# A change to a kernel

A Trainium2 kernel in raw Bass. Each change is traced through the code before it is run; then its result is given, and at the end why.

## The inputs

From the reference program:

~~~python
kernel_name = 'mk_adaln_ffn_d1_seqx_r2_e0f863'
~~~

The reference program's inputs, by name, type and shape:

~~~text
x: float32 [16, 512, 512]
itok_B_0_2: int32 [16]
L0_cond_W1: float32 [512, 128]
L0_cond_b1: float32 [128]
L0_cond_v: float32 [128]
L0_ffn_ln_gamma: float32 [512]
L0_ffn_ln_beta: float32 [512]
L0_ffn_fc1_q: int32 [512, 2048]
L0_ffn_fc1_scales: float32 [4, 2048]
L0_ffn_fc1_bias: float32 [2048]
L0_ffn_fc2_q: int32 [2048, 512]
L0_ffn_fc2_scales: float32 [16, 512]
L0_ffn_fc2_bias: float32 [512]
~~~

## The kernel

This version passes the check below. Parts that the changes do not touch are left out, as marked.

~~~python
from contextlib import ExitStack
import concourse.bass as bass
from concourse import mybir
ALU = mybir.AluOpType
ACT = mybir.ActivationFunctionType
AX_X = mybir.AxisListType.X
F32 = mybir.dt.float32
F32R = mybir.dt.float32r
I32 = mybir.dt.int32
P = 128
Q = 32
NEG = -1e30
EPS = 1e-5
def build(nc, x, itok, cond_w, cond_b, cond_v, gamma, beta, fc1_q, fc1_s, fc1_b, fc2_q, fc2_s, fc2_b, out):
    B, S, D = x.shape
    F = fc1_q.shape[1]
    NJ = S // P
    ND = D // P
# ... lines 19 to 25 stand in the diff
    POOL_CONSTS = 7
    HALF = S // 2
    DVE_CONSTS = 16
    A_FIRST, A_STEPS = 41, 47
    with ExitStack() as ctx:
        def sb(name, shape, dt=F32):
            return ctx.enter_context(nc.sbuf_tensor(name, shape, dt))
# ... lines 33 to 45 stand in the diff
        hT_lo = sb("hT_lo", [P, ND, S], F32R)
        xt = [sb(f"x{p}", [P, NJ, D]) for p in range(2)]
        scratch = sb("scratch", [P, NJ * SLOT])
        with ExitStack() as early:
            x_cols = [early.enter_context(nc.sbuf_tensor(f"x_cols{s}", [P, S], F32)) for s in range(ND)]
        xs_hi = [sb(f"xs_hi{i}", [P, D], F32R) for i in range(2)]
        xs_lo = [sb(f"xs_lo{i}", [P, D], F32R) for i in range(2)]
        with ExitStack() as shared:
            h_cols = shared.enter_context(nc.sbuf_tensor("h_cols", [P, NJ * ND, P], F32))
        h_f = [h_cols[:, i * NJ:(i + 1) * NJ, :].rearrange("p j n -> p (j n)") for i in range(2)]
# ... lines 56 to 60 left out
        y_f = [sb(f"y_f{i}", [P, S]) for i in range(2)]
        y_hi = [sb(f"y_hi{i}", [P, S], F32R) for i in range(2)]
        y_lo = [sb(f"y_lo{i}", [P, S], F32R) for i in range(2)]
# ... lines 64 to 73 left out
        ones = sb("ones", [P, Q])
        vec_rows = sb("vec_rows", [NROWS, P])
        vec_cols = sb("vec_cols", [P, NROWS])
        gam = vec_cols[:, 0:ND]
        bet = vec_cols[:, ND:2 * ND]
# ... lines 79 to 84 stand in the diff
        is1 = sb("is1", [P, B])
        row_i = sb("row_i", [P, NJ], I32)
        blk_i = sb("blk_i", [P, NJ], I32)
        blk_d = sb("blk_d", [P, NJ])
        part_i = sb("part_i", [P, 2], I32)
# ... lines 90 to 104 left out
        s_col = small()
        e_arg = small()
        m_sel = small()
        m_col = sb("m_col", [P, 1])
# ... lines 109 to 120 left out
        p_f = scratch[:, 2 * S:3 * S]
        c_f = scratch[:, 3 * S + Q:4 * S + Q]
        pooled = [scratch[:, J * D:(J + 1) * D] for J in range(NJ)]
        xt_rows = [scratch[:, s * S:(s + 1) * S] for s in range(ND)]
        wc_f = scratch[:, S:S + ND * P]
        def by_block(ap):
            return ap.rearrange("p (j n) -> p j n", j=NJ)
        def f32(ap):
            return ap.bitcast(F32)
        def bank(name):
            return ctx.enter_context(nc.psum_tensor(name, [P, 512], F32))
        z_ps = [bank(f"z_ps{r}") for r in range(NJ)]
        y_ps = [bank(f"y_ps{i}") for i in range(2)]
        a_ps = [bank(f"a_ps{i}") for i in range(2)]
        wc_in = sem("wc_in")
        rows_in = sem("rows_in")
        rows_tr = sem("rows_tr")
        cols_ready = sem("cols_ready")
# ... lines 139 to 149 left out
        w1_in = [sem(f"w1_in{g}") for g in range(ND)]
        w2_in = [sem(f"w2_in{g}") for g in range(ND)]
        w1_unit = {k0: sem(f"w1_unit{k0}") for k0, _ in UNITS1}
        w2_unit = {k0: sem(f"w2_unit{k0}") for k0, _ in UNITS2}
# ... lines 154 to 157 left out
        h_turned = sem("h_turned")
# ... lines 159 to 167 left out
        args_ready = sem("args_ready")
        exp_done = sem("exp_done")
# ... lines 170 to 173 left out
        xs_used = sem("xs_used")
# ... lines 175 to 184 left out
        bias_added = sem("bias_added")
        h_ready = sem("h_ready")
        h_tr = sem("h_tr")
# ... lines 188 to 243 stand in the diff
            return isinstance(b, int) and b == B - 1
        def xs_buffers(a, n):
            if is_first(a) and n >= 2:
                return y_hi[n - 2][:], y_lo[n - 2][:]
            return xs_hi[n % 2][:], xs_lo[n % 2][:]
        def first_xt(J):
            cols = slice(J * P, (J + 1) * P)
            return z_ps[J][:].rearrange("p (s n) -> p s n", s=ND), hT_hi[:, :, cols], hT_lo[:, :, cols]
        def xt_buffers(a, s):
            hi, lo = ((part_hi, part_lo), (coef, u_rows))[s % 2]
# ... lines 254 to 260 stand in the diff
        block = ctx.enter_context(nc.Block())
        @block.sync
        def _(sp):
            x_dram = x.rearrange("b (j p) d -> (b j) p d", p=P)
            out_dram = out.rearrange("b (j p) d -> (b j) p d", p=P)
            def load_x(a, p, blocks):
                for J in blocks:
                    sp.dma_start(xt[p][:, J, :], x_dram[bass.ds(a * NJ + J, 1), :, :].rearrange("a p d -> p (a d)")).then_inc(x_in[p][J], 16)
            x_split = x.rearrange("b (i q) d -> b q i d", q=Q)
            def load_columns(a):
                for s in range(ND):
                    for j in range(P // Q):
                        cols = slice(s * P + j * Q, s * P + (j + 1) * Q)
                        sp.dma_start(x_cols[s][j * Q:(j + 1) * Q, :].rearrange("q (i d) -> q i d", d=Q),
                                     x_split[bass.ds(a, 1), :, :, cols].rearrange("a q i d -> q (a i) d")).then_inc(cols_in[s], 16)
# ... lines 276 to 286 stand in the diff
                sp.dma_start(s2[:, rows, :], fc2_s[rows, :].rearrange("(o k) d -> o k d", o=1).to_broadcast([P, NG, D])).then_inc(w2_in[g], 16)
            load_x(0, 0, range(2))
            sp.dma_start(wc_f.rearrange("p (c a) -> p c a", c=ND), cond_w.rearrange("(c p) a -> p c a", p=P)).then_inc(wc_in, 16)
            sp.dma_start(tok_i[:], itok.rearrange("(o d) -> o d", o=1).to_broadcast([P, B])).then_inc(tok_in, 16)
# ... lines 291 to 293 left out
            sp.dma_start(b2h[:], fc2_b.rearrange("(o d) -> o d", o=1).to_broadcast([P, D])).then_inc(bias_in, 16)
            load_w1(1)
            load_x(1, 1, range(NJ))
            load_w2(1)
# ... lines 298 to 303 stand in the diff
                rows = scratch[:, 0:NJ * D].rearrange("p (n d) -> p n d", d=P)
                sp.wait_ge(h_ready, a * NJ + NJ)
                for i in range(P // Q):
                    for j in range(P // Q):
# ... lines 308 to 317 stand in the diff
                    sp.wait_ge(stored[J], b * 16)
                    sp.dma_start(xt[p][:, J, :], x_dram[bass.ds((b + 1) * NJ + J, 1), :, :].rearrange("a p d -> p (a d)")).then_inc(x_in[p][J], 16)
            turn(1, 0)
            turn(2, 1)
            with sp.Fori(1, B // 2 - 1) as i:
                turn(i * 2 + 1, 0)
# ... lines 324 to 331 left out
        def _(pool):
            done = [0]
            def link(ins):
                done[0] += 1
                ins.then_inc(pool_const, 1)
                pool.wait_ge(pool_const, done[0])
# ... lines 338 to 388 left out
            for n in range(NJ):
                hi, lo = xs_buffers(0, n)
                pool.wait_ge(xs_hi_done, n + 1)
                g.tensor_tensor(lo, xt[0][:, n, :], f32(hi), ALU.subtract).then_inc(xs_ready, 1)
# ... lines 393 to 395 left out
            with pool.Fori(0, B // 2 - 1) as i:
                stage_a(i * 2 + 1, 1)
                stage_a(i * 2 + 2, 0)
            stage_a(B - 1, 1)
        @block.scalar
        def _(act):
# ... lines 402 to 407 stand in the diff
                if is_first(a):
                    act.wait_ge(xt_tr, s + 1)
                else:
# ... lines 411 to 413 left out
                whole, hi, _ = xt_buffers(a, s)
                copy(hi, whole).then_inc(xt_hi, 1)
            def tanh(a, n):
                if is_first(a):
                    cols = slice(n * HALF, (n + 1) * HALF)
                    act.wait_ge(cols_ready, 1)
                    act.wait_ge(at_done, 2 * (n + 1))
                    nc.scalar.activation(th[:, cols], (a_ps[1], y_ps[1])[n][:, cols], ACT.Tanh, bias=b1c).then_inc((tanh_half, tanh_done)[n], 1)
                else:
                    act.wait_ge(at_done, a * NJ + NJ)
                    nc.scalar.activation(th, a_ps[1][:], ACT.Tanh, bias=b1c).then_inc(tanh_done, 1)
            def xs_hi_part(a, n):
                act.wait_ge(x_in[0][n], 16)
                copy(xs_buffers(a, n)[0], xt[0][:, n, :]).then_inc(xs_hi_done, 1)
            def scores(a, _):
                act.wait_ge(sc_mm, a + 1)
                copy(sc_row, a_ps[0][:]).then_inc(sc_ready, 1)
            def exp_e(a, _):
# ... lines 432 to 444 stand in the diff
            def first_coef(a, _):
                act.wait_ge(exp_done, 6)
                copy(coef[:], c_f).then_inc(coef_hi, 1)
            def u_hi_part(a, _):
                act.wait_ge(u_done, a + 1)
                copy(u_rows[:], a_ps[0][:]).then_inc(u_hi, 1)
            def pool_rows(a, J):
# ... lines 452 to 454 left out
                nc.scalar.activation(pooled[J], a_ps[J % 2][:], ACT.Copy, scale=c_row[:, J:J + 1]).then_inc(pooled_done, 1)
            def h_scaled(a, c):
                act.wait_ge(h_tr, a * ND + (c + 1))
                if c >= 2:
                    act.wait_ge(hT_done, a * ND + (c - 1))
                src = z_ps[c] if is_first(a) else a_ps[c % 2]
                nc.scalar.activation(h_f[c % 2], src[:], ACT.Identity, bias=bet[:, c:c + 1],
# ... lines 462 to 526 stand in the diff
            done = [0]
            def link(ins):
                done[0] += 1
                ins.then_inc(dve_const, 1)
                dve.wait_ge(dve_const, done[0])
            link(v.memset(e_all[:], 0.0))
# ... lines 533 to 548 left out
            def split_wc():
# ... lines 550 to 552 left out
                v.tensor_tensor(wc_flat[1], wc_f, f32(wc_flat[0]), ALU.subtract).then_inc(cond_ready, 1)
            def sum_identities():
                link(v.tensor_reduce(ident_q[:], ident[:].rearrange("p (q n) -> p n q", n=Q), AX_X, ALU.add))
            def vector_columns():
                dve.wait_ge(rows_tr, 1)
# ... lines 558 to 563 stand in the diff
                def count(self, ins):
                    self.n += 1
                    ins.then_inc(dve_step, 1)
                def wait(self):
                    dve.wait_ge(dve_step, self.base + self.n)
                def __call__(self, ins):
                    self.count(ins)
                    self.wait()
# ... lines 572 to 576 left out
            def xt_lo_part(a, s, p, ch):
                dve.wait_ge(xt_hi, a * NJ + (s + 1))
                whole, hi, lo = xt_buffers(a, s)
                v.tensor_tensor(lo, whole, f32(hi), ALU.subtract).then_inc(xt_ready, 1)
            def split_x(a, n, p, ch):
                hi, lo = xs_buffers(a, n)
# ... lines 583 to 667 left out
            def normalise(a, _, p, ch):
                for J in range(NJ):
                    dve.wait_ge(res_added, a * NJ + (J + 1))
                    v.tensor_scalar(pooled[J], pooled[J], mv[:, J, 0:1], rstd[1][:, J:J + 1], ALU.subtract,
                                    ALU.mult).then_inc(h_ready, 1)
            def turn_h(a, c, p, ch):
# ... lines 674 to 685 stand in the diff
            steps = {"TURNH": turn_h, "SPLITH": split_h, "TURN": turn_columns, "XT": xt_lo_part, "PAR": params, "SCAN": scans, "COLS": columns, "ROWMAX": row_max,
# ... lines 687 to 708 stand in the diff
                    dve.wait_ge(fc2_done, b * NF + (k - 1))
                if not is_first(b):
# ... lines 711 to 743 stand in the diff
                    weights[name](n)
                elif name == "COLUMNS":
                    vector_columns()
                elif name == "WC":
# ... lines 748 to 767 stand in the diff
            def keep_busy(n):
                for _ in range(n):
                    mm(z_ps[0][:], wc_hi[:, 0, :], wc_hi[:].rearrange("p c a -> p (c a)"), start=True, stop=True)
            def keep_busy_early(n):
                zeros = e_all[:].rearrange("p j q -> p (j q)")
                for _ in range(n):
                    mm(y_ps[0][:, 0:P], zeros, zeros, start=True, stop=True)
            def transpose_first_x(J):
                pe.wait_ge(x_in[0][J], 16)
                for s in range(ND):
# ... lines 778 to 784 stand in the diff
                o = (a_ps[1], y_ps[1])[n][:, cols]
                pe.wait_ge((cond_ready, cols_ready)[n], 1)
                pe.wait_ge(xt_ready, 2 * (n + 1))
                for s in range(ND):
                    mm(o, wc_hi[:, s, :], hT_hi[:, s, cols], start=(s == 0), stop=False)
                    mm(o, wc_hi[:, s, :], hT_lo[:, s, cols], start=False, stop=False)
                    last = mm(o, wc_lo[:, s, :], hT_hi[:, s, cols], start=False, stop=(s == ND - 1))
                last.then_inc(at_done, 2)
            def scores_first(n):
                cols = slice(n * HALF, (n + 1) * HALF)
# ... lines 795 to 797 left out
                last = mm(a_ps[0][:, cols], v_bc[:], th[:, cols], start=True, stop=True)
                if n == 1:
                    last.then_inc(sc_mm, 1)
            def score_columns():
                for J in range(NJ):
                    last = mm(y_ps[0][:, 2 * J:2 * J + 2], th[:, J * P:(J + 1) * P], v_bc[:, 0:2], start=True, stop=True)
# ... lines 804 to 838 left out
            def pool_block(a, J, p):
# ... lines 840 to 848 left out
                hi, lo = xs_buffers(a, J)
# ... lines 850 to 854 left out
                mm(o, coef[:, cols], u_rows[:], start=False, stop=True).then_inc(pz_done, 1)
            def transpose_first_h(J):
                pe.wait_ge(h_ready, J + 1)
                for c in range(ND):
                    last = nc.tensor.transpose(z_ps[c][:, J * P:(J + 1) * P], pooled[J][:, c * P:(c + 1) * P], ident[:])
                    if J == NJ - 1:
                        last.then_inc(h_tr, 1)
            def transpose_h(a, c):
                if c == 0:
                    pe.wait_ge(h_ready, a * NJ + NJ)
                if c >= 2:
                    pe.wait_ge(h_affine, a * ND + (c - 1))
# ... lines 867 to 942 stand in the diff
            transpose_first_x(0)
            transpose_first_x(1)
            transpose_rows()
# ... lines 946 to 956 left out
            for name, n in PE_FIRST:
                if name == "DSUM":
# ... lines 959 to 961 left out
                    for arguments in (1, 2):
                        pe.wait_ge(args_ready, arguments)
# ... lines 964 to 967 left out
                keep_busy(4)
            pe.wait_ge(dve_step, 38)
            keep_busy(3)
# ... lines 971 to 983 stand in the diff
def kernel(**inputs):
    import numpy as _np
    import concourse.bacc as _bacc
# ... lines 987 to 994 left out
    shape = arrays["in_x_dram"].shape
# ... lines 996 to 999 left out
~~~

## The check

Each version is built for the chip and then run in the instruction-level simulator with its race detector on. The run must end, and the outputs must be finite and agree with the reference within bounds. A version can fail by a data race, a semaphore race, a deadlock, NaN or inf, wrong values, a read of memory that it has not written, or a refusal by the build. The simulator fills memory that was never written with NaN and refuses most reads of bytes that still belong to an earlier tile. The race detector takes semaphore waits and drains, with what follows from them, as order. Queue order serves between TensorE's matmuls and transposes, except in the row-tile case below; on another engine it does not order a compute instruction's write after an earlier compute instruction's read, whatever the distance. It also counts as data races, when nothing orders them, two engines on one PSUM bank and 32-partition quadrant, reads included; two matmuls from different row tiles of one tiling mode into one bank and quadrant; and two Pool instructions in which different Q7 cores both read or both write the same 16 partitions, the cores being counted from each operand's start partition. A wait on an engine's compute instruction covers its earlier compute instructions. Most reads of SBUF or PSUM bytes last written under another tensor's name are refused, padding included.

## Change 1, to the kernel above

~~~diff
--- before.py
+++ after.py
@@ -19,7 +19,11 @@
     NF = F // P
     UNITS1 = ((0, 2), (2, 3), (3, 4), (4, 6), (6, 8), (8, 10), (10, 12), (12, 16))
     UNITS2 = ((0, 1), (1, 2), (2, 4), (4, 6), (6, 8), (8, 10), (10, 12), (12, 16))
-    NROWS = 2 * ND + NF + 2
+    NROWS = 2 * ND + NF + 2 + ND * NF
+    NG = NF // ND
+    NH = NF // 2
+    SLOTS = 2 * NF
+    PARTS = 2 * (ND - 1) * NH
     assert tuple(cond_w.shape) == (D, P)
     assert S == 512 and D == 512 and NJ == 4 and ND == 4 and NF == 16 and B % 2 == 0
     SLOT = 544
@@ -33,13 +37,14 @@
         def sem(name):
             return ctx.enter_context(nc.semaphore(name))
         with ExitStack() as raw:
-            q1, s1, q2, s2 = (raw.enter_context(nc.sbuf_tensor(name, shape, dt)) for name, shape, dt in (
-                ("fc1_codes", [P, ND, F], I32), ("fc1_scaled", [P, ND, F], F32),
+            q1, q2, s2 = (raw.enter_context(nc.sbuf_tensor(name, shape, dt)) for name, shape, dt in (
+                ("fc1_codes", [P, ND, F], I32),
                 ("fc2_codes", [P, NF, D], I32), ("fc2_scaled", [P, NF, D], F32)))
-        w1_hi = sb("w1_hi", [P, ND, F], F32R)
-        w1_lo = sb("w1_lo", [P, ND, F], F32R)
+        w1 = sb("w1", [P, ND, F], F32R)
         w2_hi = sb("w2_hi", [P, NF, D], F32R)
         w2_lo = sb("w2_lo", [P, NF, D], F32R)
+        e1 = [sb(f"e1_{i}", [P, ND, NG * P]) for i in range(2)]
+        h_rows = sb("h_rows", [P, ND, S])
         wc_hi = sb("wc_hi", [P, ND, P], F32R)
         wc_lo = sb("wc_lo", [P, ND, P], F32R)
         hT_hi = sb("hT_hi", [P, ND, S], F32R)
@@ -79,6 +84,10 @@
         b1 = vec_cols[:, 2 * ND:2 * ND + NF]
         v_col = vec_cols[:, 2 * ND + NF:2 * ND + NF + 1]
         b1c = vec_cols[:, 2 * ND + NF + 1:2 * ND + NF + 2]
+        s1_col = vec_cols[:, 2 * ND + NF + 2:NROWS]
+        mant = sb("mant", [P, ND * NF])
+        inv_mant = sb("inv_mant", [P, ND * NF])
+        ratio = sb("ratio", [P, (ND - 1) * NF])
         tok_i = sb("tok_i", [P, B], I32)
         tok = sb("tok", [P, B])
         is0 = sb("is0", [P, B])
@@ -188,56 +197,61 @@
         h_affine = sem("h_affine")
         hT_hi_done = sem("hT_hi_done")
         hT_done = sem("hT_done")
+        part_done = sem("part_done")
+        scaled = sem("scaled")
+        ratio_ready = sem("ratio_ready")
         fc1_done = sem("fc1_done")
         silu_done = sem("silu_done")
         yhi_done = sem("yhi_done")
         split_done = sem("split_done")
         fc2_done = sem("fc2_done")
         final_done = sem("final_done")
-        last_rows = sem("last_rows")
-        LAST = 2 * NF - 4
-        PE_PLAN = {7: [("AT", 0)], 8: [("AT", 1)], 9: [("AT", 2)], 10: [("AT", 3)], 11: [("SC", 0)], 17: [("USUM", 0), ("U", 0)], 19: [("DSUM", 0)],
-                   21: [("PZ", 0)], 22: [("PZ", 1)], 23: [("PZ", 2)], 24: [("PZ", 3)]}
-        ACT_PLAN = {6: [("XT", 0)], 7: [("XT", 1)], 8: [("XT", 2)], 9: [("XT", 3)], 10: [("TANH", 0)],
-                    11: [("SC", 0)], 15: [("EXPE", 0), ("EXP", 0)], 17: [("U", 0)], 21: [("PZ", 0)], 22: [("PZ", 1)],
-                    23: [("PZ", 2)], 24: [("PZ", 3)]}
-        DVE_PLAN = {5: [("TURN", 0)], 6: [("TURN", 1), ("XT", 0)], 7: [("TURN", 2), ("XT", 1)],
-                    8: [("TURN", 3), ("XT", 2)], 9: [("XT", 3)], 10: [("PAR", 0)],
-                    11: [("SCAN", 0)], 12: [("COLS", 0)], 13: [("ROWMAX", 0)], 14: [("ARGS", 0)], 15: [("XS", 0)],
-                    16: [("PC", 0)], 17: [("USUM", 0)], 18: [("U", 0), ("XS", 1)], 19: [("DSUM", 0)],
-                    21: [("LN", 0), ("XS", 2)], 22: [("LN", 1), ("XS", 3)], 23: [("LN", 2)], 24: [("LN", 3)],
-                    25: [("RSTD", 0)], 26: [("H", 0)]}
+        z_rows = sem("z_rows")
+        PE_PLAN = {-2: [("AT", 0)], -1: [("AT", 1)], 0: [("AT", 2)], 1: [("AT", 3)], 2: [("SC", 0)],
+                   9: [("USUM", 0), ("U", 0)], 11: [("DSUM", 0)], 13: [("PZ", 0)], 14: [("PZ", 1)], 15: [("PZ", 2)],
+                   16: [("PZ", 3)]}
+        ACT_PLAN = {-4: [("XT", 0)], -3: [("XT", 1)], -1: [("XT", 2)], 0: [("XT", 3)], 1: [("TANH", 0)], 2: [("SC", 0)],
+                    7: [("EXPE", 0), ("EXP", 0)], 8: [("EXP", 1)], 9: [("EXP", 2)], 10: [("U", 0)], 13: [("PZ", 0)],
+                    14: [("PZ", 1)], 15: [("PZ", 2)], 16: [("PZ", 3)]}
+        DVE_PLAN = {-4: [("TURN", 0), ("TURN", 1)], -3: [("XT", 0), ("TURN", 2)], -2: [("XT", 1), ("TURN", 3)],
+                    -1: [("XT", 2)], 0: [("XT", 3)], 1: [("PAR", 0)], 3: [("SCAN", 0)], 4: [("COLS", 0)],
+                    5: [("ROWMAX", 0)], 6: [("ARGS", 0)], 7: [("XS", 0)], 10: [("PC", 0), ("USUM", 0)],
+                    11: [("U", 0), ("XS", 1)], 12: [("DSUM", 0)], 14: [("LN", 0), ("XS", 2)],
+                    15: [("LN", 1), ("XS", 3)], 16: [("LN", 2)], 17: [("LN", 3)], 18: [("RSTD", 0)], 19: [("H", 0)]}
+        PE_TURN = {24: [("TH", 0), ("TH", 1)], 25: [("TH", 2)], 26: [("TH", 3)]}
+        ACT_TURN = {24: [("HF", 0)], 25: [("HF", 1)], 26: [("HF", 2)], 27: [("HF", 3)]}
+        DVE_TURN = {27: [("SPLITH", 0), ("SPLITH", 1)], 28: [("SPLITH", 2), ("SPLITH", 3)]}
+        ACT_MOVED = {25: [("AFFINE", 0), ("AFFINE", 1)], 26: [("AFFINE", 2), ("AFFINE", 3)]}
+        DVE_MOVED = {24: [("TURNH", 0), ("TURNH", 1), ("TURNH", 2), ("TURNH", 3)], 26: [("SPLITH", 0), ("SPLITH", 1)],
+                     27: [("SPLITH", 2)], 28: [("SPLITH", 3)]}
+        DELAY = 4
         PE_FIRST = [("USUM", 0), ("U", 0), ("DSUM", 0), ("PZ", 0), ("PZ", 1), ("PZ", 2), ("PZ", 3)]
         ACT_FIRST = [("XT", 0), ("XT", 1), ("XT", 2), ("XT", 3), ("XSH", 0), ("TANH", 0), ("XSH", 1), ("TANH", 1),
                      ("XSH", 2), ("XSH", 3), ("EXPE", 0), ("USUM", 0), ("U", 0), ("EXP", 0), ("COEF", 0), ("PZ", 0),
-                     ("PZ", 1), ("PZ", 2), ("PZ", 3), ("W1", 0), ("W1", 2)]
+                     ("PZ", 1), ("PZ", 2), ("PZ", 3)]
         DVE_FIRST = [("XT", 0), ("WC", 0), ("XT", 1), ("XT", 2), ("XT", 3), ("COLUMNS", 0), ("PAR", 0), ("IDQ", 0),
                      ("SCAN", 0), ("COLS", 0), ("ROWMAX", 0), ("ARGS", 0), ("U", 0), ("PC", 0), ("DSUM", 0),
-                     ("D1", 0), ("LN", 0), ("LN", 1), ("D1", 2), ("LN", 2), ("LN", 3), ("RSTD", 0), ("H", 0), ("L1", 0)]
-        DVE_LATE = {0: [("D1", 3), ("D2", 1), ("L1", 3)], 1: [("L2", 1), ("D1", 4)], 2: [("L1", 4), ("D2", 2)],
-                    3: [("L2", 2)], 4: [("D1", 6)], 5: [("D2", 4), ("L1", 6)], 6: [("L2", 4), ("D1", 8)],
-                    7: [("D2", 6), ("L1", 8)], 8: [("L2", 6)], 9: [("D1", 10)], 10: [("D2", 8), ("L1", 10)],
-                    11: [("L2", 8)], 14: [("D2", 10)], 15: [("D1", 12), ("L2", 10)], 16: [("D2", 12)], 17: [("L1", 12)],
-                    19: [("L2", 12)]}
-        ACT_LATE = {0: [("W1", 3)], 1: [("W2", 1), ("W1", 4)], 2: [("W2", 2)], 4: [("W1", 6)], 5: [("W2", 4)],
-                    6: [("W1", 8)], 7: [("W2", 6)], 9: [("W1", 10)], 10: [("W2", 8)], 14: [("W2", 10)],
-                    16: [("W1", 12)], 17: [("W2", 12)]}
-        PE_STEADY = {1: [("AT", 0)], 2: [("AT", 1)], 3: [("AT", 2)], 4: [("AT", 3)], 5: [("SC", 0)],
-                     11: [("USUM", 0), ("U", 0)], 13: [("DSUM", 0)], 15: [("PZ", 0)], 16: [("PZ", 1)],
-                     17: [("PZ", 2)], 18: [("PZ", 3)]}
-        ACT_STEADY = {0: [("XT", 0)], 1: [("XT", 1)], 2: [("XT", 2)], 3: [("XT", 3)], 4: [("TANH", 0)], 5: [("SC", 0)],
-                      9: [("EXPE", 0), ("EXP", 0)], 11: [("U", 0)], 15: [("PZ", 0)], 16: [("PZ", 1)], 17: [("PZ", 2)],
-                      18: [("PZ", 3)], 26: [("AFFINE", 0), ("AFFINE", 1), ("AFFINE", 2), ("AFFINE", 3)]}
-        DVE_STEADY = {0: [("TURN", 0), ("TURN", 1), ("XT", 0)], 1: [("TURN", 2), ("XT", 1)], 2: [("TURN", 3), ("XT", 2)],
-                      3: [("XT", 3)], 4: [("PAR", 0)], 5: [("SCAN", 0)], 6: [("COLS", 0)], 7: [("ROWMAX", 0)],
-                      8: [("ARGS", 0)], 9: [("XS", 0)], 10: [("PC", 0)], 11: [("USUM", 0)], 12: [("U", 0), ("XS", 1)],
-                      13: [("DSUM", 0)], 15: [("LN", 0), ("XS", 2)], 16: [("LN", 1), ("XS", 3)], 17: [("LN", 2)],
-                      18: [("LN", 3)], 19: [("RSTD", 0)], 20: [("H", 0)],
-                      26: [("TURNH", 0), ("TURNH", 1), ("TURNH", 2), ("TURNH", 3)], 27: [("SPLITH", 0), ("SPLITH", 1)]}
+                     ("D1", 0), ("LN", 0), ("LN", 1), ("D1", 2), ("LN", 2), ("LN", 3), ("RATIO", 0), ("RSTD", 0), ("H", 0)]
+        DVE_LATE = {0: [("L2", 1), ("D1", 4)], 1: [("D2", 2)], 3: [("L2", 2)], 4: [("D2", 4)], 5: [("D1", 6)], 6: [("L2", 4)],
+                    8: [("D2", 6)], 9: [("D1", 8)], 10: [("L2", 6)], 12: [("D2", 8)], 13: [("D1", 10)], 14: [("L2", 8)],
+                    16: [("D2", 10)], 17: [("D1", 12)], 18: [("L2", 10)], 19: [("D2", 12)], 22: [("L2", 12)]}
+        ACT_LATE = {2: [("W2", 2)], 5: [("W2", 4)], 9: [("W2", 6)], 13: [("W2", 8)], 17: [("W2", 10)], 20: [("W2", 12)]}
         def by_pe(a):
             return isinstance(a, int) and a <= 1
-        def plan(b, early, steady):
-            return early if isinstance(b, int) and b == 0 else steady
+        def cond_steps(b, i, steps, turn, moved):
+            first = isinstance(b, int) and b == 0
+            out = []
+            if not (isinstance(b, int) and b == B - 1):
+                out += [(1, name, n) for name, n in steps.get(i - DELAY if first else i, []) if first or i >= 0]
+                out += [(1, name, n) for name, n in (turn if first else moved).get(i, [])]
+            if not (isinstance(b, int) and b >= B - 2):
+                out += [(2, name, n) for name, n in steps.get(i - SLOTS, [])]
+            return out
+        def fc1_slot(i):
+            g, c = divmod(i + 5, ND)
+            return g // NH, 2 * (g % NH), c
+        def part_count(b, k, c):
+            return b * PARTS + (k // 2) * 2 * (ND - 1) + c * 2 + k % 2 + 1
         def is_first(a):
             return isinstance(a, int) and a == 0
         def is_last(b):
@@ -254,7 +268,9 @@
             return first_xt(s) if is_first(a) else (xt_rows[s], hi[:], lo[:])
         def w1_views(k0):
             cols = slice(k0 * P, dict(UNITS1)[k0] * P)
-            return tuple(t[:, :, cols] for t in (q1, s1, w1_hi, w1_lo))
+            g = k0 // NG
+            part = slice((k0 - g * NG) * P, (dict(UNITS1)[k0] - g * NG) * P)
+            return q1[:, :, cols], e1[g % 2][:, :, part], w1[:, :, cols]
         def w2_views(k0):
             part = slice(k0, dict(UNITS2)[k0])
             return tuple(t[:, part, :] for t in (q2, s2, w2_hi, w2_lo))
@@ -276,11 +292,10 @@
             def store(b, p, J):
                 sp.wait_ge(final_done, b * NJ + (J + 1))
                 sp.dma_start(out_dram[bass.ds(b * NJ + J, 1), :, :].rearrange("a p d -> p (a d)"), xt[p][:, J, :]).then_inc(stored[J], 16)
-            NG = NF // ND
             def load_w1(g):
                 cols = slice(g * NG * P, (g + 1) * NG * P)
                 sp.dma_start(q1[:, :, cols], fc1_q[:, cols].rearrange("(c p) f -> p c f", p=P)).then_inc(w1_in[g], 16)
-                sp.dma_start(s1[:, :, cols], fc1_s[:, cols].rearrange("(o k) f -> o k f", o=1).to_broadcast([P, ND, NG * P])).then_inc(w1_in[g], 16)
+                sp.dma_start(e1[g % 2][:], fc1_s[:, cols].rearrange("(o k) f -> o k f", o=1).to_broadcast([P, ND, NG * P])).then_inc(w1_in[g], 16)
             def load_w2(g):
                 rows = slice(g * NG, (g + 1) * NG)
                 sp.dma_start(q2[:, rows, :], fc2_q[g * NG * P:(g + 1) * NG * P, :].rearrange("(k p) d -> p k d", p=P)).then_inc(w2_in[g], 16)
@@ -298,6 +313,9 @@
             sp.wait_ge(xs_used, NJ)
             load_columns(1)
             for g in range(2, ND):
+                for k0 in w1_unit:
+                    if k0 // NG == g - 2:
+                        sp.wait_ge(w1_unit[k0], 2)
                 load_w1(g)
                 load_w2(g)
             def move_h(a):
@@ -308,10 +326,10 @@
                         piece = slice(j * Q, (j + 1) * Q)
                         sp.dma_start(h_cols[piece, :, i * Q:(i + 1) * Q], rows[i * Q:(i + 1) * Q, :, piece]).then_inc(h_moved, 16)
             def turn(b, p):
+                sp.wait_ge(xs_used, (b + 1) * NJ)
+                load_columns(b + 1)
                 if not by_pe(b):
                     move_h(b)
-                sp.wait_ge(xs_used, (b + 1) * NJ)
-                load_columns(b + 1)
                 for J in range(NJ):
                     store(b - 1, p, J)
                 for J in range(NJ):
@@ -402,6 +420,7 @@
             rows = [(gamma, 0, ND), (beta, ND, ND), (fc1_b, 2 * ND, NF), (cond_v, 2 * ND + NF, 1), (cond_b, 2 * ND + NF + 1, 1)]
             for vector, r0, n in rows:
                 act.dma_start(vec_rows[r0:r0 + n, :], vector.rearrange("(c p) -> c p", p=P)).then_inc(rows_in, 16)
+            act.dma_start(vec_rows[2 * ND + NF + 2:NROWS, :], fc1_s.rearrange("c (k p) -> (c k) p", p=P)).then_inc(rows_in, 16)
             def copy(o, i):
                 return nc.scalar.activation(o, i, ACT.Copy)
             def xt_hi_part(a, s):
@@ -432,13 +451,15 @@
                 act.wait_ge(earg_ready, a + 1)
                 nc.scalar.activation(e_all[:, :, 0:3], e_arg[:].rearrange("p (j o) -> p j o", o=1).to_broadcast([P, NJ, 3]),
                                      ACT.Exp).then_inc(exp_done, 1)
-            def exps(a, _):
+            def exps(a, n):
                 act.wait_ge(args_ready, a * 2 + 1)
-                for J in range(NJ):
-                    blk = p_f[:, J * P:(J + 1) * P]
-                    nc.scalar.activation(blk, blk, ACT.Exp, bias=s_col[:, J:J + 1]).then_inc(exp_done, 1)
-                act.wait_ge(args_ready, a * 2 + 2)
-                nc.scalar.activation(c_f, c_f, ACT.Exp, bias=m_col[:, 0:1]).then_inc(exp_done, 1)
+                for J in range(NJ) if is_first(a) else (2 * n, 2 * n + 1):
+                    if J < NJ:
+                        blk = p_f[:, J * P:(J + 1) * P]
+                        nc.scalar.activation(blk, blk, ACT.Exp, bias=s_col[:, J:J + 1]).then_inc(exp_done, 1)
+                if is_first(a) or n == 2:
+                    act.wait_ge(args_ready, a * 2 + 2)
+                    nc.scalar.activation(c_f, c_f, ACT.Exp, bias=m_col[:, 0:1]).then_inc(exp_done, 1)
             def first_usum(a, _):
                 act.wait_ge(usum_done, 1)
                 nc.scalar.activation(u_sums[:], a_ps[1][:, 0:1].to_broadcast([P, Q]), ACT.Copy, scale=row_kind[:, 3:4]).then_inc(usum_ready, 1)
@@ -462,65 +483,75 @@
                                      scale=gam[:, c:c + 1]).then_inc(h_affine, 1)
             def h_scaled_rows(a, c):
                 act.wait_ge(h_turned, (a - 2) * ND + (c + 1))
-                nc.scalar.activation(xt_rows[c], xt_rows[c], ACT.Identity, bias=bet[:, c:c + 1],
+                nc.scalar.activation(h_rows[:, c, :], h_rows[:, c, :], ACT.Identity, bias=bet[:, c:c + 1],
                                      scale=gam[:, c:c + 1]).then_inc(h_affine, 1)
-            steps = {"AFFINE": h_scaled_rows, "XT": xt_hi_part, "TANH": tanh, "XSH": xs_hi_part, "SC": scores, "EXPE": exp_e, "EXP": exps,
+            steps = {"AFFINE": h_scaled_rows, "HF": h_scaled, "XT": xt_hi_part, "TANH": tanh, "XSH": xs_hi_part, "SC": scores, "EXPE": exp_e, "EXP": exps,
                      "USUM": first_usum, "COEF": first_coef, "U": u_hi_part, "PZ": pool_rows}
             def silu(b, k):
                 act.wait_ge(fc1_done, b * NF + (k + 1))
                 if k >= 2 or not is_first(b):
                     act.wait_ge(split_done, b * NF + (k - 1))
-                nc.scalar.activation(y_f[k % 2][:], y_ps[k % 2][:], ACT.Silu, bias=b1[:, k:k + 1]).then_inc(silu_done, 1)
+                nc.scalar.activation(y_f[k % 2][:], y_ps[k % 2][:], ACT.Silu, bias=b1[:, k:k + 1],
+                                     scale=mant[:, (ND - 1) * NF + k:(ND - 1) * NF + k + 1]).then_inc(silu_done, 1)
+            def rescale(b, k, c):
+                act.wait_ge(part_done, part_count(b, k, c))
+                nc.scalar.activation(y_ps[k % 2][:], y_ps[k % 2][:], ACT.Copy, scale=ratio[:, c * NF + k:c * NF + k + 1]).then_inc(scaled, 1)
             def y_hi_part(k):
                 act.wait_ge(silu_done, k + 1)
                 if k >= 2:
                     act.wait_ge(fc2_done, k - 1)
                 copy(y_hi[k % 2][:], y_f[k % 2][:]).then_inc(yhi_done, 1)
-            def w1_hi_part(k0):
-                _, wf, hi, _ = w1_views(k0)
-                act.wait_ge(w1_unit[k0], 1)
-                copy(hi, wf).then_inc(w1_unit[k0], 1)
             def w2_hi_part(k0):
                 _, wf, hi, _ = w2_views(k0)
                 act.wait_ge(w2_unit[k0], 1)
                 nc.scalar.activation(hi, wf, ACT.Copy, scale=0.5).then_inc(w2_unit[k0], 1)
-            weights = {"W1": w1_hi_part, "W2": w2_hi_part}
-            def ffn(b, with_a, first=False):
-                silu(b, 0)
-                if first:
-                    y_hi_part(0)
-                    w2_hi_part(0)
-                silu(b, 1)
-                for h in range(LAST):
-                    if h % 2 == 0:
-                        if first:
-                            y_hi_part(h // 2 + 1)
-                        silu(b, h // 2 + 2)
-                    if first:
-                        for name, k0 in ACT_LATE.get(h, []):
+            weights = {"W2": w2_hi_part}
+            def ffn(b):
+                for i in range(SLOTS):
+                    ahead, k, c = fc1_slot(i)
+                    if not (ahead and is_last(b)):
+                        for t in (k, k + 1):
+                            if c < ND - 1:
+                                rescale(b + ahead, t, c)
+                            else:
+                                silu(b + ahead, t)
+                    if is_first(b) and i % 4 == 0:
+                        y_hi_part(i // 2 + 1)
+                    if is_first(b) and i % 4 == 3 and i < SLOTS - 1:
+                        y_hi_part((i + 1) // 2)
+                    for ahead, name, n in cond_steps(b, i, ACT_PLAN, ACT_TURN, ACT_MOVED):
+                        steps[name](b + ahead, n)
+                    if is_first(b):
+                        for name, k0 in ACT_LATE.get(i, []):
                             weights[name](k0)
-                    if with_a:
-                        for name, n in plan(b, ACT_PLAN, ACT_STEADY).get(h, []):
-                            steps[name](b + 1, n)
-                if first:
-                    y_hi_part(NF - 1)
-                if with_a and by_pe(b + 1):
-                    for c in range(ND):
-                        h_scaled(b + 1, c)
             for name, n in ACT_FIRST:
                 if name in weights:
                     weights[name](n)
                 else:
                     steps[name](0, n)
-            for c in range(ND):
+            for c in range(3):
                 h_scaled(0, c)
-            ffn(0, True, True)
-            ffn(1, True)
+            act.wait_ge(ratio_ready, 1)
+            for t in (0, 1):
+                rescale(0, t, 0)
+            h_scaled(0, 3)
+            for c in (1, 2):
+                for t in (0, 1):
+                    rescale(0, t, c)
+            for t in (0, 1):
+                silu(0, t)
+            y_hi_part(0)
+            for k0 in (0, 1):
+                w2_hi_part(k0)
+            for t in (2, 3):
+                rescale(0, t, 0)
+            ffn(0)
+            ffn(1)
             with act.Fori(1, B // 2 - 1) as i:
-                ffn(i * 2, True)
-                ffn(i * 2 + 1, True)
-            ffn(B - 2, True)
-            ffn(B - 1, False)
+                ffn(i * 2)
+                ffn(i * 2 + 1)
+            ffn(B - 2)
+            ffn(B - 1)
         @block.vector
         def _(dve):
             v = nc.vector
@@ -558,6 +589,13 @@
                 v.tensor_copy(vec_cols[:], y_ps[1][:, 0:NROWS]).then_inc(cols_ready, 1)
                 dve.wait_ge(cols_ready, 1)
                 v.tensor_copy(v_bc[:], v_col.to_broadcast([P, P])).then_inc(v_ready, 1)
+            def scale_ratios():
+                dve.wait_ge(cols_ready, 1)
+                bits = mant[:].bitcast(I32)
+                link(v.tensor_scalar(bits, s1_col.bitcast(I32), 9, 9, ALU.logical_shift_left, ALU.logical_shift_right))
+                link(v.tensor_tensor(bits, bits, ones[:, 0:1].bitcast(I32).to_broadcast([P, ND * NF]), ALU.bitwise_or))
+                link(v.reciprocal(inv_mant[:], mant[:]))
+                v.tensor_tensor(ratio[:], mant[:, 0:(ND - 1) * NF], inv_mant[:, NF:ND * NF], ALU.mult).then_inc(ratio_ready, 1)
             class Chain:
                 def __init__(self, a):
                     self.base, self.n = 0 if is_first(a) else a * A_STEPS - (A_STEPS - A_FIRST), 0
@@ -674,12 +712,15 @@
                 if c == 0:
                     dve.wait_ge(h_moved, (a - 1) * 256)
                 chunk = h_cols[:].rearrange("p (j c) n -> p j c n", j=NJ)[:, :, c, :]
-                v.transpose(by_block(xt_rows[c]), chunk).then_inc(h_turned, 1)
+                v.transpose(by_block(h_rows[:, c, :]), chunk).then_inc(h_turned, 1)
             def split_h(a, c, p=None, ch=None):
                 dve.wait_ge(h_affine, a * ND + (c + 1))
-                if c == 0 and not is_first(a):
-                    dve.wait_ge(fc1_done, a * NF)
-                f = h_f[c % 2] if by_pe(a) else xt_rows[c]
+                if not is_first(a):
+                    if c < ND - 1:
+                        dve.wait_ge(part_done, part_count(a - 1, NF - 1, c))
+                    else:
+                        dve.wait_ge(fc1_done, a * NF)
+                f = h_f[c % 2] if by_pe(a) else h_rows[:, c, :]
                 v.tensor_copy(hT_hi[:, c, :], f).then_inc(hT_hi_done, 1)
                 dve.wait_ge(hT_hi_done, a * ND + (c + 1))
                 v.tensor_tensor(hT_lo[:, c, :], f, f32(hT_hi[:, c, :]), ALU.subtract).then_inc(hT_done, 1)
@@ -687,22 +728,21 @@
                      "ARGS": exp_args, "PC": split_pc, "USUM": move_usum, "DSUM": row_scale,
                      "XS": split_x, "U": split_u, "LN": row_stats, "RSTD": row_rstd, "H": normalise}
             def w1_values(k0):
-                q, sc, _, _ = w1_views(k0)
-                dve.wait_ge(w1_in[k0 // ND], 32)
-                v.scalar_tensor_tensor(sc, q, -128.0, sc, ALU.add, ALU.mult).then_inc(w1_unit[k0], 1)
+                q, e, w = w1_views(k0)
+                bits = e.bitcast(I32)
+                dve.wait_ge(w1_in[k0 // NG], 32)
+                v.tensor_scalar(bits, bits, 23, 23, ALU.logical_shift_right, ALU.logical_shift_left).then_inc(w1_unit[k0], 1)
+                dve.wait_ge(w1_unit[k0], 1)
+                v.scalar_tensor_tensor(w, q, -128.0, e, ALU.add, ALU.mult).then_inc(w1_unit[k0], 1)
             def w2_values(k0):
                 q, sc, _, _ = w2_views(k0)
                 dve.wait_ge(w2_in[k0 // ND], 32)
                 v.scalar_tensor_tensor(sc, q, -128.0, sc, ALU.add, ALU.mult).then_inc(w2_unit[k0], 1)
-            def w1_lo_part(k0):
-                _, wf, hi, lo = w1_views(k0)
-                dve.wait_ge(w1_unit[k0], 2)
-                v.tensor_tensor(lo, wf, f32(hi), ALU.subtract).then_inc(w1_unit[k0], 1)
             def w2_lo_part(k0):
                 _, wf, hi, lo = w2_views(k0)
                 dve.wait_ge(w2_unit[k0], 2)
                 v.scalar_tensor_tensor(lo, wf, 0.5, f32(hi), ALU.mult, ALU.subtract).then_inc(w2_unit[k0], 1)
-            weights = {"D1": w1_values, "D2": w2_values, "L1": w1_lo_part, "L2": w2_lo_part}
+            weights = {"D1": w1_values, "D2": w2_values, "L2": w2_lo_part}
             def split_y(b, k):
                 dve.wait_ge(silu_done, b * NF + (k + 1))
                 if k >= 2 or not is_first(b):
@@ -711,33 +751,35 @@
                     v.tensor_copy(y_hi[k % 2][:], y_f[k % 2][:]).then_inc(yhi_done, 1)
                 dve.wait_ge(yhi_done, b * NF + (k + 1))
                 v.tensor_tensor(y_lo[k % 2][:], y_f[k % 2][:], f32(y_hi[k % 2][:]), ALU.subtract).then_inc(split_done, 1)
-            def finish(b, p):
+            def finish(b, p, r):
+                if r < NJ - 1:
+                    dve.wait_ge(z_rows, b * (NJ - 1) + (r + 1))
+                else:
+                    dve.wait_ge(fc2_done, b * NF + NF)
+                dve.wait_ge(bias_added, b * NJ + (r + 1))
+                v.tensor_tensor(xt[p][:, r, :], z_ps[r][:], xt[p][:, r, :], ALU.add).then_inc(final_done, 1)
+            def ffn(b, p):
+                chains = {1: Chain(b + 1), 2: Chain(b + 2)}
+                for i in range(SLOTS):
+                    if i % 4 == 0:
+                        split_y(b, i // 2 + 1)
+                    if i % 4 == 3 and i < SLOTS - 1:
+                        split_y(b, (i + 1) // 2)
+                    if i == SLOTS - 1:
+                        if not is_last(b):
+                            split_y(b + 1, 0)
+                        finish(b, p, 0)
+                        finish(b, p, 1)
+                    for ahead, name, n in cond_steps(b, i, DVE_PLAN, DVE_TURN, DVE_MOVED):
+                        steps[name](b + ahead, n, p if ahead == 2 else 1 - p, chains[ahead])
+                    if is_first(b):
+                        for name, k0 in DVE_LATE.get(i, []):
+                            weights[name](k0)
+                finish(b, p, 2)
+                finish(b, p, 3)
+                assert chains[2].n == 0
                 if not is_last(b):
-                    dve.wait_ge(fc2_done, b * NF + NF)
-                for r in range(NJ):
-                    if is_last(b):
-                        dve.wait_ge(last_rows, r + 1)
-                    dve.wait_ge(bias_added, b * NJ + (r + 1))
-                    v.tensor_tensor(xt[p][:, r, :], z_ps[r][:], xt[p][:, r, :], ALU.add).then_inc(final_done, 1)
-            def ffn(b, p, with_a, first=False):
-                ch = Chain(b + 1)
-                split_y(b, 0)
-                if first:
-                    w2_lo_part(0)
-                for h in range(LAST + 1):
-                    if h % 2 == 0:
-                        split_y(b, h // 2 + 1)
-                    if first:
-                        for name, k0 in DVE_LATE.get(h, []):
-                            weights[name](k0)
-                    if with_a:
-                        for name, n in plan(b, DVE_PLAN, DVE_STEADY).get(h, []):
-                            steps[name](b + 1, n, 1 - p, ch)
-                if with_a:
-                    assert ch.n == A_STEPS, ch.n
-                    for c in range(0 if by_pe(b + 1) else 2, ND):
-                        split_h(b + 1, c)
-                finish(b, p)
+                    assert chains[1].n == A_STEPS, chains[1].n
             ch = Chain(0)
             for name, n in DVE_FIRST:
                 if name in weights:
@@ -748,20 +790,25 @@
                     split_wc()
                 elif name == "IDQ":
                     sum_identities()
+                elif name == "RATIO":
+                    scale_ratios()
                 else:
                     steps[name](0, n, 0, ch)
             assert ch.n == A_FIRST, ch.n
             for c in range(ND):
                 split_h(0, c)
-            w1_lo_part(2)
+            w1_values(3)
             w2_values(0)
-            ffn(0, 0, True, True)
-            ffn(1, 1, True)
+            w2_values(1)
+            split_y(0, 0)
+            w2_lo_part(0)
+            ffn(0, 0)
+            ffn(1, 1)
             with dve.Fori(1, B // 2 - 1) as i:
-                ffn(i * 2, 0, True)
-                ffn(i * 2 + 1, 1, True)
-            ffn(B - 2, 0, True)
-            ffn(B - 1, 1, False)
+                ffn(i * 2, 0)
+                ffn(i * 2 + 1, 1)
+            ffn(B - 2, 0)
+            ffn(B - 1, 1)
         @block.tensor
         def _(pe):
             mm = nc.tensor.matmul
@@ -778,7 +825,7 @@
                     last = nc.tensor.transpose(z_ps[J][:, s * P:(s + 1) * P], xt[0][:, J, s * P:(s + 1) * P], ident[:])
                 last.then_inc(xt_tr, 1)
             def transpose_rows():
-                pe.wait_ge(rows_in, 16 * 5)
+                pe.wait_ge(rows_in, 16 * 6)
                 nc.tensor.transpose(y_ps[1][:, 0:NROWS], vec_rows[:], ident[0:NROWS, 0:NROWS]).then_inc(rows_tr, 1)
             def project_first(n):
                 cols = slice(n * HALF, (n + 1) * HALF)
@@ -867,76 +914,61 @@
                 for J in range(NJ):
                     last = nc.tensor.transpose(a_ps[c % 2][:, J * P:(J + 1) * P], pooled[J][:, c * P:(c + 1) * P], ident[:])
                 last.then_inc(h_tr, 1)
+            def turn_h(a, c, p):
+                transpose_h(a, c)
             steps = {"AT": project, "SC": scores, "U": u_sum, "USUM": e_sums, "DSUM": p_sums,
-                     "PZ": pool_block}
-            def fc1(b, k):
-                if k >= 2 or not is_first(b):
-                    pe.wait_ge(silu_done, b * NF + (k - 1))
-                if is_first(b) and k in w1_unit:
-                    pe.wait_ge(w1_unit[k], 3)
-                o, cols = y_ps[k % 2][:], slice(k * P, (k + 1) * P)
+                     "PZ": pool_block, "TH": turn_h}
+            def fc1(b, k, c):
+                if c == 0:
+                    if k >= 2 or not is_first(b):
+                        pe.wait_ge(silu_done, b * NF + (k - 1))
+                    if is_first(b) and k in w1_unit:
+                        pe.wait_ge(w1_unit[k], 2)
+                else:
+                    pe.wait_ge(scaled, part_count(b, k, c - 1))
+                if k == 0:
+                    pe.wait_ge(hT_done, b * ND + (c + 1))
+                o, w = y_ps[k % 2][:], w1[:, c, k * P:(k + 1) * P]
+                mm(o, w, hT_hi[:, c, :], start=(c == 0), stop=False, skip_group_check=True)
+                last = mm(o, w, hT_lo[:, c, :], start=False, stop=True, skip_group_check=True)
+                last.then_inc(part_done if c < ND - 1 else fc1_done, 1)
+            def fc1_first_pair():
+                pe.wait_ge(w1_unit[0], 2)
                 for c in range(ND):
-                    if k == 0:
-                        pe.wait_ge(hT_done, b * ND + (c + 1))
-                    mm(o, w1_hi[:, c, cols], hT_hi[:, c, :], start=(c == 0), stop=False)
-                    mm(o, w1_hi[:, c, cols], hT_lo[:, c, :], start=False, stop=False)
-                    last = mm(o, w1_lo[:, c, cols], hT_hi[:, c, :], start=False, stop=(c == ND - 1))
-                last.then_inc(fc1_done, 1)
-            def fc1_first_pair():
-                pe.wait_ge(w1_unit[0], 3)
-                for c in range(ND):
-                    hi, lo = hT_hi[:, c, :], hT_lo[:, c, :]
-                    cols = [slice(k * P, (k + 1) * P) for k in range(2)]
                     pe.wait_ge(hT_hi_done, c + 1)
-                    mm(y_ps[0][:], w1_hi[:, c, cols[0]], hi, start=(c == 0), stop=False)
-                    mm(y_ps[0][:], w1_lo[:, c, cols[0]], hi, start=False, stop=False)
-                    if c < ND - 1:
-                        mm(y_ps[1][:], w1_hi[:, c, cols[1]], hi, start=(c == 0), stop=False)
-                        mm(y_ps[1][:], w1_lo[:, c, cols[1]], hi, start=False, stop=False)
-                        pe.wait_ge(hT_done, c + 1)
-                        mm(y_ps[0][:], w1_hi[:, c, cols[0]], lo, start=False, stop=False)
-                        mm(y_ps[1][:], w1_hi[:, c, cols[1]], lo, start=False, stop=False)
-                    else:
-                        pe.wait_ge(hT_done, c + 1)
-                        mm(y_ps[0][:], w1_hi[:, c, cols[0]], lo, start=False, stop=True).then_inc(fc1_done, 1)
-                        mm(y_ps[1][:], w1_hi[:, c, cols[1]], hi, start=False, stop=False)
-                        mm(y_ps[1][:], w1_lo[:, c, cols[1]], hi, start=False, stop=False)
-                        mm(y_ps[1][:], w1_hi[:, c, cols[1]], lo, start=False, stop=True).then_inc(fc1_done, 1)
-            def fc2(b, k):
-                if is_first(b) and k in w2_unit:
-                    pe.wait_ge(w2_unit[k], 3)
-                pe.wait_ge(split_done, b * NF + (k + 1))
+                    for k in range(2):
+                        if c > 0:
+                            pe.wait_ge(scaled, part_count(0, k, c - 1))
+                        mm(y_ps[k][:], w1[:, c, k * P:(k + 1) * P], hT_hi[:, c, :], start=(c == 0), stop=False, skip_group_check=True)
+                    pe.wait_ge(hT_done, c + 1)
+                    for k in range(2):
+                        last = mm(y_ps[k][:], w1[:, c, k * P:(k + 1) * P], hT_lo[:, c, :], start=False, stop=True, skip_group_check=True)
+                        last.then_inc(part_done if c < ND - 1 else fc1_done, 1)
+            def fc2(b, k, r):
+                if r == 0:
+                    if is_first(b) and k in w2_unit:
+                        pe.wait_ge(w2_unit[k], 3)
+                    pe.wait_ge(split_done, b * NF + (k + 1))
                 if k == 0 and not is_first(b):
-                    pe.wait_ge(final_done, b * NJ)
-                for r in range(NJ):
-                    rows = slice(r * P, (r + 1) * P)
-                    mm(z_ps[r][:], y_hi[k % 2][:, rows], w2_hi[:, k, :], start=(k == 0), stop=False)
-                    mm(z_ps[r][:], y_hi[k % 2][:, rows], w2_lo[:, k, :], start=False, stop=False)
-                    last = mm(z_ps[r][:], y_lo[k % 2][:, rows], w2_hi[:, k, :], start=False, stop=(k == NF - 1))
-                    if is_last(b) and k == NF - 1:
-                        last.then_inc(last_rows, 1)
-                if not (is_last(b) and k == NF - 1):
+                    pe.wait_ge(final_done, (b - 1) * NJ + (r + 1))
+                rows = slice(r * P, (r + 1) * P)
+                mm(z_ps[r][:], y_hi[k % 2][:, rows], w2_hi[:, k, :], start=(k == 0), stop=False)
+                mm(z_ps[r][:], y_hi[k % 2][:, rows], w2_lo[:, k, :], start=False, stop=False)
+                last = mm(z_ps[r][:], y_lo[k % 2][:, rows], w2_hi[:, k, :], start=False, stop=(k == NF - 1))
+                if r == NJ - 1:
                     last.then_inc(fc2_done, 1)
-            def ffn(b, p, with_a):
-                for h in range(LAST):
-                    if h % 2 == 0:
-                        fc1(b, h // 2 + 2)
-                    else:
-                        fc2(b, h // 2)
-                    if with_a:
-                        for name, n in plan(b, PE_PLAN, PE_STEADY).get(h, []):
-                            steps[name](b + 1, n, 1 - p)
-                if with_a and by_pe(b + 1):
-                    transpose_h(b + 1, 0)
-                    transpose_h(b + 1, 1)
-                fc2(b, NF - 2)
-                if with_a and by_pe(b + 1):
-                    transpose_h(b + 1, 2)
-                    transpose_h(b + 1, 3)
-                fc2(b, NF - 1)
-                if with_a:
-                    fc1(b + 1, 0)
-                    fc1(b + 1, 1)
+                elif k == NF - 1:
+                    last.then_inc(z_rows, 1)
+            def ffn(b, p):
+                for i in range(SLOTS):
+                    ahead, k, c = fc1_slot(i)
+                    if not (ahead and is_last(b)):
+                        fc1(b + ahead, k, c)
+                        fc1(b + ahead, k + 1, c)
+                    for ahead, name, n in cond_steps(b, i, PE_PLAN, PE_TURN, {}):
+                        steps[name](b + ahead, n, p if ahead == 2 else 1 - p)
+                    for r in (2 * (i % 2), 2 * (i % 2) + 1):
+                        fc2(b, i // 2, r)
             pe.wait_ge(dve_const, 1)
             keep_busy_early(5)
             pe.wait_ge(pool_const, 4)
@@ -971,13 +1003,15 @@
             for J in range(NJ):
                 transpose_first_h(J)
             fc1_first_pair()
-            ffn(0, 0, True)
-            ffn(1, 1, True)
+            for k in (2, 3):
+                fc1(0, k, 0)
+            ffn(0, 0)
+            ffn(1, 1)
             with pe.Fori(1, B // 2 - 1) as i:
-                ffn(i * 2, 0, True)
-                ffn(i * 2 + 1, 1, True)
-            ffn(B - 2, 0, True)
-            ffn(B - 1, 1, False)
+                ffn(i * 2, 0)
+                ffn(i * 2 + 1, 1)
+            ffn(B - 2, 0)
+            ffn(B - 1, 1)
 _INS = ['x', 'itok_B_0_2', 'L0_cond_W1', 'L0_cond_b1', 'L0_cond_v', 'L0_ffn_ln_gamma', 'L0_ffn_ln_beta',
         'L0_ffn_fc1_q', 'L0_ffn_fc1_scales', 'L0_ffn_fc1_bias', 'L0_ffn_fc2_q', 'L0_ffn_fc2_scales',
         'L0_ffn_fc2_bias']
~~~

### Trace

1. Hunks in order.
- Constants: NROWS = 8+16+2+64 = 90; new NG, NH, SLOTS = 32, PARTS = 48.
- Buffers: `fc1_scaled`, `w1_hi` and `w1_lo` go; `w1`, `e1` (two), `h_rows`, `mant`, `inv_mant` and `ratio` come.
- Semaphores: `part_done`, `scaled`, `ratio_ready`, `z_rows` come; `last_rows` goes.
- Plans: 32 slots, `DELAY` 4, the tables `*_TURN` and `*_MOVED`, and `cond_steps`, `fc1_slot`, `part_count`.
- SP: loads go to `e1[g % 2]`, with waits on `w1_unit`; `turn` loads columns before `move_h`.
- ACT: one more row DMA, `exps` in parts, `rescale` on y_ps, a new `ffn`.
- DVE: `scale_ratios`, new `w1_values`, `split_h` waits, `finish` per row, a new `ffn`.
- PE: `fc1` per (k, c), `fc2` per r, `rows_in` at 96, a new `ffn`.

2. Memory. `raw` closes before `w1`, so `w1` (32 KiB) can lie on `fc1_codes`, `w2_hi` on `fc2_codes` and `w2_lo` on `fc2_scaled`. `scalar_tensor_tensor(w, q, -128.0, e, ...)` then writes each element over its own code, and later reads use the name `w1`. Space shrinks: 128 KiB becomes 96 + 16 (`e1`) + 8 (`h_rows`) plus under 1 KiB of columns. Closed.

3. Is `e1` overwritten too early? g=2 waits for units 0, 2, 3 to reach 2; g=3 waits for units 4 and 6. DVE does D1 0 and 2 in `DVE_FIRST`, `w1_values(3)` before `ffn`, D1 4 in slot 0 and D1 6 in slot 5. D1 8 in slot 9 needs the g=2 load, already released by then. Closed.

4. Arithmetic. `e` keeps only sign and exponent, and `mant` holds the mantissa or-ed with the bits of `ones`. With r_c = m_c / m_{c+1}, the chain ((P0·r0 + P1)·r1 + P2)·r2 + P3, times m3 in `silu`, gives the sum of m_c·P_c. `ratio` uses columns 0:48 of `mant` and 16:64 of `inv_mant`, which agrees. The fill of `ones` is left out.

5. Accumulation over an ACT-written bank. Only c=0 has `start`; later matmuls have `start=False`. The Trainium skill's PSUM page says engine writes leave the written-bits alone and a matmul adds where the bit is set. The bits are set by c=0 on the whole bank, so the scaled value is added to. For the rescales PE waits on `scaled` and ACT on `part_done`, so a rescale never shares the bank with a matmul. Closed.

6. Counts. `part_count(0,2,0)` = 0+6+0+0+1 = 7, after six increments from the first pair. `part_count(0,15,0)` = 42+0+1+1 = 44. `fc1_slot(0)` gives (0,2,1); slot 26 gives i+5 = 31, so k=14, c=3; slot 27 gives the next block's k=0, c=0. These agree with the preamble, which does k=0,1 fully and c=0 of k=2,3.

7. Steady splits. DVE does split 1 in slot 0, 2 in slot 3, 3 in slot 4, up to 14 in slot 27, 15 in slot 28. PE's `fc2` for k starts in slot 2k, so k=2 at slot 4 follows the split of slot 3. In block 0 ACT makes the high parts: `y_hi_part(i // 2 + 1)` at i%4==0 and `y_hi_part((i + 1) // 2)` at i%4==3. So 13 comes in slot 24, 14 in slot 27 and 15 in slot 28.

8. Block 0, start. ACT slot 0 runs rescale(2,1), rescale(3,1), y_hi 1, then XT 0 for a=1. DVE slot 0 runs split 1 (needs y_hi 1, earlier in ACT's slot), then TURN 0 and 1, which XT 0 can use. No cycle. XT 2 in ACT slot 3 follows AT 0 in PE slot 2. Slot 3 closes too: y_hi 2 on ACT precedes XT 2.

9. Block 0, the turn of h for a=1. The tables are:
`ACT_TURN = {24: [("HF", 0)], 25: [("HF", 1)], 26: [("HF", 2)], 27: [("HF", 3)]}`
`DVE_TURN = {27: [("SPLITH", 0), ("SPLITH", 1)], ...}`
`cond_steps` takes them with `.get(i)`, not delayed.
PE transposes 0 and 1 in slot 24; TH 2 in slot 25 waits for `h_affine` ≥ 5, from HF 0 in ACT slot 24. That part proceeds.

10. Question: can HF 2 in ACT slot 26 get its buffer? `h_scaled(1, 2)` has `if c >= 2: act.wait_ge(hT_done, a * ND + (c - 1))`, so `hT_done` ≥ 5. Block 0's four `split_h` calls give 4; the fifth comes only from `split_h(1, 0)`, SPLITH 0 in DVE slot 27.

11. What stands before SPLITH 0 on DVE? In `ffn`, `if i % 4 == 3 and i < SLOTS - 1: split_y(b, (i + 1) // 2)` runs ahead of the `cond_steps` loop. At i=27 that is `split_y(0, 14)`, which ends with `dve.wait_ge(yhi_done, b * NF + (k + 1))`, that is 15. For the first block DVE does not make the copy (`if not is_first(b)`), so only ACT's `y_hi_part` raises `yhi_done`.

12. Where is ACT's fifteenth increment? After the preamble's y_hi 0 and slots 0 to 24, parts 0 to 13 are done: 14 increments. `y_hi_part(14)` is issued in ACT slot 27, after all of slot 26. ACT is held in slot 26 at HF 2. So ACT waits for `hT_done` 5, which needs DVE past `split_y(0,14)`, which waits for `yhi_done` 15, which needs ACT in slot 27. The cycle is closed, with no other producer of either semaphore printed.

13. Does any earlier slot make SPLITH 0? `DVE_PLAN` has no SPLITH, and `DVE_MOVED`, with SPLITH 0 at 26, serves only later blocks. Those need no ACT high part and use `h_rows`, whose AFFINE waits only on `h_turned`, so they would not meet this cycle.

14. Other places. `turn(b)` loads columns after `xs_used` for b, met in slots 13 to 16, ahead of h in slot 19, so the swap closes. XT for a=2 in slot 28 follows SPLITH 2 and 3 in DVE order before TURN. `finish` rows wait on `z_rows` or `fc2_done`.

15. Forecast. No certain earlier fault was found. The cycle in steps 10 to 12 is in program order on two in-order queues, so it is met on every schedule, in block 0 at slots 26 and 27. The kernel should stop with ACT at `hT_done` 5 and DVE at `yhi_done` 15.

Verdict before the run: it deadlocks (chance of passing: 4 in 100).

### Result

The version deadlocked.

~~~text
DeadlockException: Deadlock detected!
simulate(): machine quiescent with 33 timeline(s) still parked — deadlock:
  core 0 I-1034: parked on SemWait { wait: SyncWait { sync_type: semaphore, id: 188, ant_name: Some("hT_done"), wait_mode: sem_ge_imm, wait_value: Some(5), wait_reg: None }, receive_overhead_ns: 8 }
  core 0 I-119: parked on SemWait { wait: SyncWait { sync_type: semaphore, id: 197, ant_name: Some("final_done"), wait_mode: sem_ge_imm, wait_value: Some(1), wait_reg: None }, receive_overhead_ns: 0 }
  core 0 I-2735: parked on SemWait { wait: SyncWait { sync_type: semaphore, id: 194, ant_name: Some("yhi_done"), wait_mode: sem_ge_imm, wait_value: Some(15), wait_reg: None }, receive_overhead_ns: 7 }
  core 0 I-4945: parked on SemWait { wait: SyncWait { sync_type: semaphore, id: 188, ant_name: Some("hT_done"), wait_mode: sem_ge_imm, wait_value: Some(5), wait_reg: None }, receive_overhead_ns: 29 }
[cut]
~~~

## Trying a fix

Steps 10 to 12 found it: ACT is parked on `hT_done` 5 (`HF` 2, slot 26), DVE on `yhi_done` 15 in `split_y(0, 14)`, ahead of `SPLITH` 0 in slot 27. `final_done` 1 is SP's store; the rest is cut. Moving ACT's copy earlier would also free `HF` 2, but `rescale(1, 0, 0)` in slot 27 needs `SPLITH` 0 regardless.

~~~diff
--- before.py
+++ after.py
@@ -221,5 +221,5 @@
         PE_TURN = {24: [("TH", 0), ("TH", 1)], 25: [("TH", 2)], 26: [("TH", 3)]}
         ACT_TURN = {24: [("HF", 0)], 25: [("HF", 1)], 26: [("HF", 2)], 27: [("HF", 3)]}
-        DVE_TURN = {27: [("SPLITH", 0), ("SPLITH", 1)], 28: [("SPLITH", 2), ("SPLITH", 3)]}
+        DVE_TURN = {26: [("SPLITH", 0)], 27: [("SPLITH", 1)], 28: [("SPLITH", 2), ("SPLITH", 3)]}
         ACT_MOVED = {25: [("AFFINE", 0), ("AFFINE", 1)], 26: [("AFFINE", 2), ("AFFINE", 3)]}
         DVE_MOVED = {24: [("TURNH", 0), ("TURNH", 1), ("TURNH", 2), ("TURNH", 3)], 26: [("SPLITH", 0), ("SPLITH", 1)],
~~~

In slot 26 `SPLITH` 0 needs only `h_affine` 5 from ACT slot 24 and `part_done` 44 from PE slot 23, so `hT_done` reaches 5. `HF` 2, `fc1(1, 0, 0)` and both rescales of slot 27 follow, then `y_hi_part(14)`, `SPLITH` 1 and `HF` 3. No buffer or count changes. The risk is a fault hidden in later blocks, in the left-out waits of `TURN` and `XT`, or in the values. Chance of passing: 77 in 100.

The patched version passed the check.

The run confirms that block 0 gets past slots 26 and 27 and that all later blocks end with right values; the patched version was not run on a chip. The patch cures the fault and gives up none of the change. "regardless" does not rule the other place out: with `y_hi_part(14)` between `silu` 14 and `HF` 2, `SPLITH` 0 in slot 27 could still serve `rescale(1, 0, 0)` (not run). "needs only" leaves out `hT_hi_done` 5, which `SPLITH` 0 raises itself.

## Why change 1 failed

The deciding rule comes from the code: each engine's program meets its waits in order, so a wait placed first holds back every increment behind it. The earlier kernel called `h_scaled(1, c)` after `y_hi_part(NF - 1)`, and `split_h(1, c)` after every `split_y(0, k)`, so no such cycle arose. The Trainium skill's page "Debugging Trainium Hangs" names unsatisfiable semaphore waits as a cause, so a chip would hang too (not run).

The trace in hindsight. The forecast was right, and steps 10 to 12 decided it.

Step 12 is too wide in "no other producer of either semaphore printed": `split_y` prints a second `yhi_done` increment, but `if not is_first(b)` shuts it off in block 0, as step 11 had said. The cycle stands.

Step 14's "met in slots 13 to 16" rests on left-out lines, since no increment of `xs_used` is printed. For b = 1 its slots are also off: `DELAY` puts that block's plan entries 13 to 16 in slots 17 to 20 and h in slot 23; the order is the same.

Step 15 omits PE, likely the second engine parked at `hT_done` 5, before `fc1(1, 0, 0)` in slot 27. The patched version settles the remaining doubts for the simulator.

To carry over. When a change interleaves two chains in per-slot tables for several engines, lay each engine's slots side by side. For each wait check that its producer is not queued behind another wait which the waiting engine itself must satisfy later, and do the first block apart where it uses other producers.
